# Expert block start-up: primed shift-row loads, credit on the shift semaphores, and a stricter count check in the wait helper

A Trainium2 kernel in raw Bass, reviewed for correctness before it was run.

## The reference

~~~python
import numpy as np
import jax
import jax.numpy as jnp
def _softmax(x, axis=-1):
    return jax.nn.softmax(x, axis=axis)
def _gelu(x):
    return jax.nn.gelu(x, approximate=True)
def _silu(x):
    return jax.nn.silu(x)
def _sigmoid(x):
    return jax.nn.sigmoid(x)
def _layernorm(x, axis=-1, eps=1e-05):
    m = jnp.mean(x, axis=axis, keepdims=True)
    v = jnp.var(x, axis=axis, keepdims=True)
    return (x - m) / jnp.sqrt(v + eps)
def _scatter_add(tgt, idx, src, axis=0):
    return tgt.at[idx].add(src)
def _segment_sum(src, seg, n):
    return jax.ops.segment_sum(src, seg, n)
kernel_name = 'mk_sandwich_d1_jaxref_r4_0585ee'
def setup_inputs(seed: int=0):
    np.random.seed(seed)
    _w = jnp.asarray
    def _L0_attn_setup():
        import jax, jax.numpy as jnp
        import numpy as np
        B, S, D, H = (4, 512, 256, 1024)
        EPS = 1e-12
        def _linear(x, W, b):
            return x @ W.T + b
        key = jax.random.key(seed)
        ks = jax.random.split(key, 14)
        s = lambda d: 1.0 / np.sqrt(d)
        return {'x': jax.random.normal(ks[0], (B, S, D), dtype=jnp.float32), 'Wq': jax.random.normal(ks[1], (D, D), dtype=jnp.float32) * s(D), 'bq': jax.random.normal(ks[2], (D,), dtype=jnp.float32) * 0.01, 'Wk': jax.random.normal(ks[3], (D, D), dtype=jnp.float32) * s(D), 'bk': jax.random.normal(ks[4], (D,), dtype=jnp.float32) * 0.01, 'Wv': jax.random.normal(ks[5], (D, D), dtype=jnp.float32) * s(D), 'bv': jax.random.normal(ks[6], (D,), dtype=jnp.float32) * 0.01, 'W1': jax.random.normal(ks[7], (D, D), dtype=jnp.float32) * s(D), 'b1': jax.random.normal(ks[8], (D,), dtype=jnp.float32) * 0.01, 'W2': jax.random.normal(ks[9], (H, D), dtype=jnp.float32) * s(D), 'b2': jax.random.normal(ks[10], (H,), dtype=jnp.float32) * 0.01, 'W3': jax.random.normal(ks[11], (D, H), dtype=jnp.float32) * s(H), 'b3': jax.random.normal(ks[12], (D,), dtype=jnp.float32) * 0.01}
    _L0_attn_in = _L0_attn_setup()
    def _L0_ffn_setup():
        import jax, jax.numpy as jnp
        import numpy as np
        D_MODEL = 256
        N_HEADS = 16
        N_EXPERTS = 8
        TOP_K = 2
        EXPERT_HIDDEN = D_MODEL * 4 // N_EXPERTS
        def layer_norm(x, g, b, eps=1e-05):
            mu = jnp.mean(x, axis=-1, keepdims=True)
            var = jnp.var(x, axis=-1, keepdims=True)
            return (x - mu) * jax.lax.rsqrt(var + eps) * g + b
        key = jax.random.key(seed)
        ks = jax.random.split(key, 12)
        s = 1.0 / np.sqrt(D_MODEL)
        return {'x': jax.random.normal(ks[0], (2, 512, D_MODEL), dtype=jnp.float32), 'Wq': jax.random.normal(ks[1], (D_MODEL, D_MODEL), dtype=jnp.float32) * s, 'Wk': jax.random.normal(ks[2], (D_MODEL, D_MODEL), dtype=jnp.float32) * s, 'Wv': jax.random.normal(ks[3], (D_MODEL, D_MODEL), dtype=jnp.float32) * s, 'Wo': jax.random.normal(ks[4], (D_MODEL, D_MODEL), dtype=jnp.float32) * s, 'g1': jnp.ones((D_MODEL,), jnp.float32), 'b1': jnp.zeros((D_MODEL,), jnp.float32), 'g2': jnp.ones((D_MODEL,), jnp.float32), 'b2': jnp.zeros((D_MODEL,), jnp.float32), 'Wg': jax.random.normal(ks[5], (D_MODEL, N_EXPERTS), dtype=jnp.float32) * s, 'W1': jax.random.normal(ks[6], (N_EXPERTS, D_MODEL, EXPERT_HIDDEN), dtype=jnp.float32) * s, 'W2': jax.random.normal(ks[7], (N_EXPERTS, EXPERT_HIDDEN, D_MODEL), dtype=jnp.float32) * (1.0 / np.sqrt(EXPERT_HIDDEN))}
    _L0_ffn_in = _L0_ffn_setup()
    _d = {'L0_attn_x': _L0_attn_in['x'], 'L0_attn_Wq': _L0_attn_in['Wq'], 'L0_attn_bq': _L0_attn_in['bq'], 'L0_attn_Wk': _L0_attn_in['Wk'], 'L0_attn_bk': _L0_attn_in['bk'], 'L0_attn_Wv': _L0_attn_in['Wv'], 'L0_attn_bv': _L0_attn_in['bv'], 'L0_attn_W1': _L0_attn_in['W1'], 'L0_attn_b1': _L0_attn_in['b1'], 'L0_attn_W2': _L0_attn_in['W2'], 'L0_attn_b2': _L0_attn_in['b2'], 'L0_attn_W3': _L0_attn_in['W3'], 'L0_attn_b3': _L0_attn_in['b3'], 'L0_ffn_Wq': _L0_ffn_in['Wq'], 'L0_ffn_Wk': _L0_ffn_in['Wk'], 'L0_ffn_Wv': _L0_ffn_in['Wv'], 'L0_ffn_Wo': _L0_ffn_in['Wo'], 'L0_ffn_g1': _L0_ffn_in['g1'], 'L0_ffn_b1': _L0_ffn_in['b1'], 'L0_ffn_g2': _L0_ffn_in['g2'], 'L0_ffn_b2': _L0_ffn_in['b2'], 'L0_ffn_Wg': _L0_ffn_in['Wg'], 'L0_ffn_W1': _L0_ffn_in['W1'], 'L0_ffn_W2': _L0_ffn_in['W2']}
    _x0 = _d['L0_attn_x']
    _d['L0_attn_x'] = jax.random.normal(jax.random.fold_in(jax.random.key(seed), 1), (4, 1024, 256), dtype=_x0.dtype)
    del _x0
    return _d
def reference(L0_attn_x, L0_attn_Wq, L0_attn_bq, L0_attn_Wk, L0_attn_bk, L0_attn_Wv, L0_attn_bv, L0_attn_W1, L0_attn_b1, L0_attn_W2, L0_attn_b2, L0_attn_W3, L0_attn_b3, L0_ffn_Wq, L0_ffn_Wk, L0_ffn_Wv, L0_ffn_Wo, L0_ffn_g1, L0_ffn_b1, L0_ffn_g2, L0_ffn_b2, L0_ffn_Wg, L0_ffn_W1, L0_ffn_W2):
    def _L0_attn_ref(x, Wq, bq, Wk, bk, Wv, bv, W1, b1, W2, b2, W3, b3):
        import jax, jax.numpy as jnp
        import numpy as np
        B, S, D, H = (4, 512, 256, 1024)
        EPS = 1e-12
        def _linear(x, W, b):
            return x @ W.T + b
        Q = _linear(x, Wq, bq)
        K = _linear(x, Wk, bk)
        V = _linear(x, Wv, bv)
        Q = Q / jnp.maximum(jnp.linalg.norm(Q, axis=2, keepdims=True), EPS)
        K = K / jnp.maximum(jnp.linalg.norm(K, axis=2, keepdims=True), EPS)
        sim = jnp.einsum('bqd,bkd->bqk', Q, K)
        attn = jax.nn.softmax(sim, axis=2)
        out = jnp.einsum('bqk,bkd->bqd', attn, V)
        h = jax.nn.relu(_linear(out, W1, b1))
        h = jax.nn.relu(_linear(h, W2, b2))
        return _linear(h, W3, b3)
    def _L0_ffn_ref(x, Wq, Wk, Wv, Wo, g1, b1, g2, b2, Wg, W1, W2):
        import jax, jax.numpy as jnp
        import numpy as np
        D_MODEL = 256
        N_HEADS = 16
        N_EXPERTS = 8
        TOP_K = 2
        EXPERT_HIDDEN = D_MODEL * 4 // N_EXPERTS
        def layer_norm(x, g, b, eps=1e-05):
            mu = jnp.mean(x, axis=-1, keepdims=True)
            var = jnp.var(x, axis=-1, keepdims=True)
            return (x - mu) * jax.lax.rsqrt(var + eps) * g + b
        B, S, D = x.shape
        H, dk = (N_HEADS, D // N_HEADS)
        xn = layer_norm(x, g1, b1)
        q = (xn @ Wq).reshape(B, S, H, dk).transpose(0, 2, 1, 3)
        k = (xn @ Wk).reshape(B, S, H, dk).transpose(0, 2, 1, 3)
        v = (xn @ Wv).reshape(B, S, H, dk).transpose(0, 2, 1, 3)
        scores = jnp.einsum('bhqd,bhkd->bhqk', q, k) / np.sqrt(dk)
        attn = jax.nn.softmax(scores, axis=-1)
        o = jnp.einsum('bhqk,bhkd->bhqd', attn, v)
        o = o.transpose(0, 2, 1, 3).reshape(B, S, D) @ Wo
        x = x + o
        xn2 = layer_norm(x, g2, b2)
        xf = xn2.reshape(B * S, D)
        gate = xf @ Wg
        topv, topi = jax.lax.top_k(gate, TOP_K)
        probs = jax.nn.softmax(topv, axis=-1)
        cw = jnp.sum(jax.nn.one_hot(topi, N_EXPERTS, dtype=xf.dtype) * probs[..., None], axis=1)
        h = jax.nn.relu(jnp.einsum('td,edh->teh', xf, W1))
        y = jnp.einsum('teh,ehd->ted', h, W2)
        moe = jnp.einsum('ted,te->td', y, cw).reshape(B, S, D)
        return x + moe
    x = L0_attn_x
    x = x + _layernorm(_L0_attn_ref(_layernorm(x, axis=-1), L0_attn_Wq, L0_attn_bq, L0_attn_Wk, L0_attn_bk, L0_attn_Wv, L0_attn_bv, L0_attn_W1, L0_attn_b1, L0_attn_W2, L0_attn_b2, L0_attn_W3, L0_attn_b3), axis=-1)
    x = x + _layernorm(_L0_ffn_ref(_layernorm(x, axis=-1), L0_ffn_Wq, L0_ffn_Wk, L0_ffn_Wv, L0_ffn_Wo, L0_ffn_g1, L0_ffn_b1, L0_ffn_g2, L0_ffn_b2, L0_ffn_Wg, L0_ffn_W1, L0_ffn_W2), axis=-1)
    return x
_drawn_inputs = setup_inputs
def setup_inputs(seed=0):
    import zlib
    import numpy as np
    out = dict(_drawn_inputs(seed))
    spreads = {'L0_ffn_g1': (1.0, 0.2),
     'L0_ffn_b1': (0.0, 0.1),
     'L0_ffn_g2': (1.0, 0.2),
     'L0_ffn_b2': (0.0, 0.1)}
    factors = {'L0_attn_bq': 31.812, 'L0_attn_bk': 64.0}
    for name, (base, spread) in spreads.items():
        noise = np.random.default_rng([zlib.crc32(name.encode()), seed]).standard_normal(out[name].shape)
        drawn = base * np.exp(spread * noise) if base else spread * noise
        out[name] = jnp.asarray(drawn.astype(out[name].dtype))
    for name, factor in factors.items():
        out[name] = (out[name] * factor).astype(out[name].dtype)
    return out
~~~

## The kernel before

This version passed the check below.

Parts that the change does not touch are left out, as marked.

~~~python
from contextlib import ExitStack
import concourse.bass as bass
from concourse import mybir
ACT = mybir.ActivationFunctionType
ALU = mybir.AluOpType
AX = mybir.AxisListType
F32 = mybir.dt.float32
F32R = mybir.dt.float32r
BF16 = mybir.dt.bfloat16
U32 = mybir.dt.uint32
P = 128
B, S, D = 4, 1024, 256
HID = 1024
NH, DK = 16, 16
NE, EH = 8, 128
T = S // P
K = D // P
HALF = 512
C = S // HALF
TH = T // C
M2 = HID // P
LN_EPS = 1e-5
NORM_FLOOR = 1e-24
PARTS = 3
STACK = 6 * DK
SHIFT_ROWS = 2
HPI = 4
VW = 32
LAST_M = 9
class Signal:
    def __init__(self, ctx, nc, name, per, credit=0):
        self.sem, self.per, self.credit = nc.alloc_semaphore(name), per, credit
    def at(self, b, n, more=0):
        n += self.credit
        assert n >= 0
        return b * self.per + more + n
def split_weights(nc, ident, mhalf, sources):
    with ExitStack() as ctx:
        stages = [ctx.enter_context(nc.sbuf_tensor(f"stage_{hi.name}", list(dram.shape), F32))
                  for dram, hi, lo in sources]
        loaded = [nc.alloc_semaphore(f"loaded_{hi.name}") for _, hi, _ in sources]
        hi_done = nc.alloc_semaphore(f"hi_done_from_{sources[0][1].name}")
        zeroed = nc.alloc_semaphore(f"ident_zeroed_{sources[0][1].name}")
        block = ctx.enter_context(nc.Block())
        @block.sync
        def _(sp):
            for (dram, hi, lo), stage, sem in zip(sources, stages, loaded):
                sp.dma_start(stage[:], dram).then_inc(sem, 16)
        @block.gpsimd
        def _(pool):
            if ident is not None:
                pool.memset(mhalf[:, :], -0.5)
                pool.memset(ident[:, :], 0.0).then_inc(zeroed, 1)
                pool.wait_ge(zeroed, 1)
                pool.affine_select(out=ident[:, :], in_=ident[:, :], compare_op=ALU.not_equal, fill=1.0,
                                   base=0, pattern=[[-1, P]], channel_multiplier=1)
        @block.scalar
        def _(act):
            for (dram, hi, lo), stage, sem in zip(sources, stages, loaded):
                act.wait_ge(sem, 16)
                act.activation(hi[:], stage[:], ACT.Copy).then_inc(hi_done, 1)
        @block.vector
        def _(dve):
            for n, ((dram, hi, lo), stage) in enumerate(zip(sources, stages)):
                dve.wait_ge(hi_done, n + 1)
                dve.tensor_tensor(lo[:], stage[:], hi[:].bitcast(F32), ALU.subtract)
class LayerNorm:
    def __init__(self, ctx, nc, name, mhalf):
        self.stats = ctx.enter_context(nc.sbuf_tensor(f"{name}_stats", [P, T, 6], F32))
        self.mean_var = ctx.enter_context(nc.sbuf_tensor(f"{name}_mean_var", [P, T, 2], F32))
        self.var_eps = ctx.enter_context(nc.sbuf_tensor(f"{name}_var_eps", [P, T], F32))
        self.rstd = ctx.enter_context(nc.sbuf_tensor(f"{name}_rstd", [P, T], F32))
        self.mhalf = mhalf
        self.stats_done = Signal(ctx, nc, f"{name}_stats_done", T)
        self.stats_seen = nc.alloc_semaphore(f"{name}_stats_seen")
        self.moments_done = Signal(ctx, nc, f"{name}_moments_done", T)
        self.eps_added = Signal(ctx, nc, f"{name}_eps_added", C)
        self.rstd_ready = Signal(ctx, nc, f"{name}_rstd_ready", C)
    def tile_stats(self, dve, b, t, src):
        dve.bn_stats(self.stats[:, t, :], src).then_inc(self.stats_done.sem, 1)
    def half_moments(self, dve, b, c):
        dve.wait_ge(self.stats_done.sem, self.stats_done.at(b, TH * c + TH))
        dve.sem_inc(self.stats_seen, 1)
        for t in range(TH * c, TH * c + TH):
            dve.bn_aggr(self.mean_var[:, t, :], self.stats[:, t, :]).then_inc(self.moments_done.sem, 1)
        dve.wait_ge(self.moments_done.sem, self.moments_done.at(b, TH * c + TH))
        dve.tensor_scalar(self.var_eps[:, TH * c:TH * c + TH], self.mean_var[:, TH * c:TH * c + TH, 1],
# ... lines 88 to 102 left out
def cosine_block(nc, outer, ident, mhalf, x, x1, weights, b_qk, b_v, b_1, b_2, b_3):
    wqk, wv, w1, w2, w3 = weights
    with ExitStack() as ctx:
        def sb(name, shape, dt=F32):
            return ctx.enter_context(nc.sbuf_tensor(name, shape, dt))
# ... lines 108 to 135 left out
        banks = ctx.enter_context(nc.psum_tensor("banks", [P, 8, HALF], F32))
        X, Y = 0, 4
        ln_in = LayerNorm(ctx, nc, "ln_in", mhalf)
        ln_out = LayerNorm(ctx, nc, "ln_out", mhalf)
        consts = nc.alloc_semaphore("consts_loaded")
        ones_set = nc.alloc_semaphore("v_ones_set")
# ... lines 142 to 161 left out
        NF = 2 * (T + K + M2)
# ... lines 163 to 176 left out
        CUT_P = [0, T]
# ... lines 178 to 544 left out
def expert_block(nc, ident, mhalf, x1, out, weights, wg_in, cols):
    wqk, wv, wo, w1, w2 = weights
    with ExitStack() as ctx:
        def sb(name, shape, dt=F32):
            return ctx.enter_context(nc.sbuf_tensor(name, shape, dt))
# ... lines 550 to 562 left out
        parts = sb("parts", [P, 2, PARTS, HALF], BF16)
        q_stack = sb("q_stack", [P, HPI, S], BF16)
        k_stack = sb("k_stack", [P, HPI, S], BF16)
        probs = sb("probs", [P, 4 * 4, HALF])
# ... lines 567 to 573 left out
        maxima = sb("maxima", [P, 2, T])
        neg = sb("neg", [T, 2, P])
        neg_hi = sb("neg_hi", [T, 2, P], BF16)
        neg_lo = sb("neg_lo", [T, 2, P], BF16)
        wg = sb("wg", [P, K, NE])
        col = {n: sb(f"norm_{n}", [P, K]) for n in cols}
        lane = sb("lane", [P, TH, NE])
        gate = sb("gate", [P, T, NE])
        top = sb("top", [P, T, 8])
        top_at = sb("top_at", [P, T, 8], U32)
        top_lane = sb("top_lane", [P, T, 2])
        gap = sb("gap", [P, T])
        gap_exp = sb("gap_exp", [P, T])
        gap_sum = sb("gap_sum", [P, T])
        share = sb("share", [P, T, 2])
        picked = sb("picked", [P, 2, TH, NE])
        weighted = sb("weighted", [P, 2, TH, NE])
        cw = sb("cw", [P, T, NE])
        cwT = sb("cwT", [TH * NE, C, P])
        banks = ctx.enter_context(nc.psum_tensor("banks_b", [P, 8, HALF], F32))
        X, Y = 0, 4
        ST, PV = 4, 6
        q_dram = nc.dram_tensor("q_parts", [B, D, PARTS, S], BF16).ap()
        k_dram = nc.dram_tensor("k_parts", [B, D, PARTS, S], BF16).ap()
        o_dram = nc.dram_tensor("o_parts", [B, NH, P, HALF], F32).ap()
        ln_z = LayerNorm(ctx, nc, "ln_z", mhalf)
        ln_a = LayerNorm(ctx, nc, "ln_a", mhalf)
        ln_m = LayerNorm(ctx, nc, "ln_m", mhalf)
        ln_o = LayerNorm(ctx, nc, "ln_o", mhalf)
        STEPS, STEP_GAP = 19, 6
        NST, NM, NMT = 2 * T, T + 1, NH * (T + 1)
        consts = nc.alloc_semaphore("b_consts_loaded")
        prepared = nc.alloc_semaphore("b_buffers_prepared")
        taken = {eng: nc.alloc_semaphore(f"wait_taken_{eng}") for eng in ("sp", "pool", "dve", "pe")}
        x1_loaded = [signal(f"b_x1_loaded{c}", 16) for c in range(C)]
        z_done = signal("z_done", T)
        a_normed = signal("a_normed", T)
        xT_ready = signal("b_xT_ready", 2 * K)
        f_done = signal("f_done", 2 * K)
        f_hi = signal("f_hi", 2 * K)
        f_lo = signal("f_lo", 2 * K, 2)
        NQ = 2 * K * C
        qk_ready = signal("b_qk_ready", NQ)
        part1_done = signal("part1_done", NQ)
        rest_done = signal("rest_done", NQ)
        part2_done = signal("part2_done", NQ)
        part3_done = signal("part3_done", NQ)
        parts_stored = [signal(f"parts_stored{n}", 16 * NQ // 2, 16) for n in range(2)]
        v_ready = signal("b_v_ready", T // 2)
        v_copied = signal("v_copied", T // 2)
        vh_ready = signal("vh_ready", NH)
        stack_loaded = [signal(f"stack_loaded{n}", 6 * 16 * NH // HPI) for n in range(HPI)]
        shift_loaded = [signal(f"shift_loaded{n}", 2 * 16 * NH // HPI) for n in range(HPI)]
        max_ready = signal("max_ready", NMT)
        max_read = signal("max_read", NMT, 2)
        neg_hi_done = signal("neg_hi_done", NH, 2)
        neg_lo_done = signal("neg_lo_done", NH, 2)
        st_ready = signal("st_ready", NH * NST)
        exp_done = signal("exp_done", NH * NST, 2)
        pv_done = signal("pv_done", 4 * NH, 8)
        o_copied = signal("o_copied", NH, 2)
        o_stored = [signal(f"o_stored{n}", 16 * NH // 2, 16) for n in range(2)]
        o_loaded = signal("o_loaded", C * 16 * 8)
        num_summed = signal("num_summed", C)
        den_summed = signal("den_summed", C)
        den_inverted = signal("b_den_inverted", C)
        o_divided = signal("o_divided", C)
        oT_hi = signal("b_oT_hi", C)
        oT_lo = signal("b_oT_lo", C)
        wo_ready = signal("wo_ready", T)
        x2_done = signal("x2_done", T)
        m_normed = signal("m_normed", T)
        xfT_ready = signal("xfT_ready", 2 * K)
        xf_done = signal("xf_done", 2 * K)
        xf_hi = signal("xf_hi", 2 * K)
        xf_lo = signal("xf_lo", 2 * K)
        gT_ready = signal("gT_ready", C)
        gT_copied = signal("gT_copied", C)
        gate_ready = signal("gate_ready", C)
        choose = signal("choose", STEPS * C)
        gap_exp_done = signal("gap_exp_done", C)
        cwT_ready = signal("cwT_ready", C)
        cwT_copied = signal("cwT_copied", C)
        cw_row_loaded = signal("cw_row_loaded", 16 * C)
        cw_spread = signal("cw_spread", C)
        up_ready = signal("up_ready", C * NE)
        up_done = signal("up_done", C * NE, C * NE)
        up_hi = signal("up_hi", C * NE)
        up_lo = signal("up_lo", C * NE)
        down_ready = signal("down_ready", T)
        y_done = signal("y_done", T, T)
        y_normed = signal("y_normed", T)
        out_done = signal("out_done", T)
        res_loaded = signal("res_loaded", 16 * C)
        out_stored = [signal(f"out_stored{c}", 16, 16) for c in range(C)]
        x1b = x1.rearrange("b (t p) d -> b p t d", p=P)
        outb = out.rearrange("b (t p) d -> b p t d", p=P)
        def m_index(q):
            return q if q < 2 else q + 1
        RING_0 = 2 * T + 1
        block = ctx.enter_context(nc.Block())
        @block.sync
        def _(sp):
            for n in cols:
                sp.dma_start(col[n][:, :], cols[n]).then_inc(consts, 16)
            sp.dma_start(wg[:, :, :], wg_in.rearrange("(k p) e -> p k e", p=P)).then_inc(consts, 16)
            def load_stack(b, slot, row):
                first = 0
                for part, many in ((0, 3), (1, 2), (2, 1)):
                    rows = slice(first, first + DK * many)
                    sp.dma_start(q_stack[rows, slot, :], q_dram[b, bass.ds(row, DK), part:part + 1, :]
                                 .rearrange("r p s -> p r s").to_broadcast([many, DK, S]))\
                        .then_inc(stack_loaded[slot].sem, 16)
                    sp.dma_start(k_stack[rows, slot, :], k_dram[b, bass.ds(row, DK), 0:many, :]
                                 .rearrange("r p s -> p r s")).then_inc(stack_loaded[slot].sem, 16)
                    first += DK * many
            def heads(b, i, last):
# ... lines 691 to 698 left out
            with sp.Fori(0, B) as b:
# ... lines 700 to 703 left out
                for n in range(NQ):
# ... lines 705 to 708 left out
                    if n == 2 * C - 1:
                        for u in range(2):
                            sp.wait_ge(parts_stored[u].sem, parts_stored[u].at(b, 16 * (n + 1) // 2))
                        sp.sem_inc(taken["sp"], 1)
                        for slot in range(HPI):
                            load_stack(b, slot, slot * DK)
                for u in range(2):
                    sp.wait_ge(parts_stored[u].sem, parts_stored[u].at(b, 16 * NQ // 2))
                sp.sem_inc(taken["sp"], 1)
                with sp.Fori(0, NH // HPI - 1) as i:
                    heads(b, i, False)
                heads(b, NH // HPI - 1, True)
                for u in range(2):
                    sp.wait_ge(o_stored[u].sem, o_stored[u].at(b, 16 * NH // 2))
                sp.sem_inc(taken["sp"], 1)
                for c in range(C):
                    if c > 0:
                        sp.wait_ge(oT_lo.sem, oT_lo.at(b, c))
                    for odd in range(2):
                        row = VW * (2 * c + odd)
                        for k in range(K):
                            some = o_dram[b, NH // K * k:NH // K * (k + 1)]
                            sp.dma_start(o_in[:, odd, k, :], some[:, row:row + DK, :]).then_inc(o_loaded.sem, 16)
                            sp.dma_start(o_in[:, 2 + odd, k, :], some[:, row + DK:row + DK + 1, :]
                                         .to_broadcast([NH // K, DK, HALF])).then_inc(o_loaded.sem, 16)
                for c in range(C):
                    sp.wait_ge(cwT_copied.sem, cwT_copied.at(b, c + 1))
                    if c > 0:
                        sp.wait_ge(cw_spread.sem, cw_spread.at(b, c))
                    sp.dma_start(cw_row[0:1, :].rearrange("o (r p) -> o r p", p=P), cwT[:, c, :])\
                        .then_inc(cw_row_loaded.sem, 16)
                for c in range(C):
                    if c > 0:
                        sp.wait_ge(out_done.sem, out_done.at(b, TH * c))
                    sp.dma_start(x_res[:, :, :], x1b[b, :, TH * c:TH * c + TH, :]).then_inc(res_loaded.sem, 16)
                for c in range(C):
                    sp.wait_ge(out_done.sem, out_done.at(b, TH * c + TH))
                    sp.dma_start(outb[b, :, TH * c:TH * c + TH, :], xn[:, TH * c:TH * c + TH, :])\
                        .then_inc(out_stored[c].sem, 16)
            for c in range(C):
                sp.wait_ge(out_stored[c].sem, out_stored[c].at(B - 1, 16))
        @block.gpsimd
        def _(pool):
            for sig in (neg_hi_done, neg_lo_done):
                pool.sem_inc(sig.sem, sig.credit)
            pool.memset(q_stack[96:P, :, :], 0.0).then_inc(prepared, 1)
            pool.memset(k_stack[96:P, :, :], 1.0).then_inc(prepared, 1)
            pool.wait_ge(prepared, 2)
            pool.memset(vh[:, :, :, :], 0.0).then_inc(prepared, 1)
            pool.wait_ge(prepared, 3)
            pool.memset(vh[:, :, :, DK:DK + 1], 1.0).then_inc(prepared, 1)
            pool.iota(lane[:, :, :], [[0, TH], [1, NE]], base=0, channel_multiplier=0,
                      allow_small_or_imprecise_dtypes=True).then_inc(prepared, 1)
            pool.wait_ge(prepared, 5)
            def negate_max(b, i, j, ring):
                slot = j % HPI
                pool.wait_ge(max_read.sem, max_read.at(b, ring, i * HPI * NM))
                before, turn = (slot + 2) % HPI, (j - 2) // HPI + 1
                pool.wait_ge(shift_loaded[before].sem, shift_loaded[before].at(b, 32 * turn, i * 32))
                pool.sem_inc(taken["pool"], 1)
                pool.tensor_copy(neg_hi[:, j % 2, :], neg[:, j % 2, :]).then_inc(neg_hi_done.sem, 1)
                pool.wait_ge(neg_hi_done.sem, neg_hi_done.at(b, j + 1, i * HPI))
                pool.tensor_tensor(neg_lo[:, j % 2, :], neg[:, j % 2, :], neg_hi[:, j % 2, :],
                                   ALU.subtract).then_inc(neg_lo_done.sem, 1)
                pool.wait_ge(neg_lo_done.sem, neg_lo_done.at(b, j + 1, i * HPI))
                pool.sem_inc(taken["pool"], 1)
                for row, src in ((STACK, neg_hi), (STACK + 1, neg_lo)):
                    pool.dma_start(q_stack[row:row + 1, slot, :].rearrange("o (t p) -> o t p", p=P),
                                   src[:, j % 2, :]).then_inc(shift_loaded[slot].sem, 16)
            def head_values(b, i, j):
                pool.wait_ge(pv_done.sem, pv_done.at(b, 4 * (j - 1), i * HPI * 4))
                pool.sem_inc(taken["pool"], 1)
                first = i * HPI * DK + j * DK
                pool.tensor_copy(vh[:, j % 2, :, 0:DK], v[:, :, bass.ds(first, DK)]).then_inc(vh_ready.sem, 1)
            def heads(b, i, last):
                for j in range(HPI):
                    if not (last and j == HPI - 1):
                        done = RING_0 + NM * j + (3 if not (last and j == HPI - 2) else 1)
                        negate_max(b, i, j + 1, done)
                        head_values(b, i, j + 1)
            with pool.Fori(0, B) as b:
                for c in range(C):
                    ln_z.half_rstd(pool, b, c)
                for c in range(C):
                    ln_a.half_rstd(pool, b, c)
                pool.wait_ge(v_copied.sem, v_copied.at(b, T // 2))
                head_values(b, 0, 0)
                negate_max(b, 0, 0, T + 1)
                with pool.Fori(0, NH // HPI - 1) as i:
                    heads(b, i, False)
                heads(b, NH // HPI - 1, True)
                for c in range(C):
                    ln_m.half_rstd(pool, b, c)
                for c in range(C):
                    pool.wait_ge(cw_row_loaded.sem, cw_row_loaded.at(b, 16 * (c + 1)))
                    if c > 0:
                        pool.wait_ge(up_done.sem, up_done.at(b, NE * c))
                    pool.sem_inc(taken["pool"], 1)
                    pool.partition_broadcast(cw_all, cw_row[0:1, :], channels=P).then_inc(cw_spread.sem, 1)
                for c in range(C):
                    ln_o.half_rstd(pool, b, c)
        @block.scalar
        def _(act):
            for sig in (exp_done, o_copied, *parts_stored, *o_stored):
                act.sem_inc(sig.sem, sig.credit)
            act.wait_ge(consts, 16 * (len(cols) + 1))
# ... lines 815 to 829 left out
                copy_o(b, i, HPI - 1)
            with act.Fori(0, B) as b:
                for n in range(2 * K):
                    c, k = divmod(n, K)
                    act.wait_ge(xT_ready.sem, xT_ready.at(b, n + 1))
                    act.wait_ge(f_lo.sem, f_lo.at(b, n - 1))
                    act.activation(f32[:, n % 2, :], banks[:, X + n, :], ACT.Identity, bias=col["b1"][:, k:k + 1],
                                   scale=col["g1"][:, k:k + 1]).then_inc(f_done.sem, 1)
                    act.wait_ge(f_done.sem, f_done.at(b, n + 1))
                    act.activation(xT[0][:, k, HALF * c:HALF * c + HALF], f32[:, n % 2, :], ACT.Copy)\
                        .then_inc(f_hi.sem, 1)
                for n in range(NQ):
                    scale = DK ** -0.5 if n // C % 2 == 0 else 1.0
                    act.wait_ge(qk_ready.sem, qk_ready.at(b, n + 1))
                    act.wait_ge(parts_stored[n % 2].sem, parts_stored[n % 2].at(b, 16 * (n // 2)))
                    act.activation(parts[:, n % 2, 0, :], banks[:, Y + n % 4, :], ACT.Copy, scale=scale)\
                        .then_inc(part1_done.sem, 1)
                    act.wait_ge(rest_done.sem, rest_done.at(b, n + 1))
                    act.activation(parts[:, n % 2, 1, :], f32[:, n % 2, :], ACT.Copy).then_inc(part2_done.sem, 1)
                for n in range(T // 2):
                    act.wait_ge(v_ready.sem, v_ready.at(b, n + 1))
                    act.activation(v[:, 2 * n:2 * n + 2, :], banks[:, X + n, :].rearrange("p (u d) -> p u d", u=2),
                                   ACT.Copy).then_inc(v_copied.sem, 1)
                with act.Fori(0, NH // HPI - 1) as i:
                    heads(b, i, False)
                heads(b, NH // HPI - 1, True)
                for c in range(C):
                    act.wait_ge(o_divided.sem, o_divided.at(b, c + 1))
                    act.activation(oT[0][:, c, :, :], o_in[:, 1, :, :], ACT.Copy).then_inc(oT_hi.sem, 1)
                for c in range(C):
                    for k in range(K):
                        n = K * c + k
                        act.wait_ge(xfT_ready.sem, xfT_ready.at(b, n + 1))
                        act.activation(xf32[:, k, :], banks[:, (X, Y)[c] + k, :], ACT.Identity,
                                       bias=col["b2"][:, k:k + 1], scale=col["g2"][:, k:k + 1]).then_inc(xf_done.sem, 1)
                        act.wait_ge(xf_done.sem, xf_done.at(b, n + 1))
                        act.activation(xfT[0][:, k, :], xf32[:, k, :], ACT.Copy).then_inc(xf_hi.sem, 1)
                    act.wait_ge(gT_ready.sem, gT_ready.at(b, c + 1))
                    if c > 0:
                        act.wait_ge(up_lo.sem, up_lo.at(b, NE * c))
                    act.activation(f32[0:NE, c, :], banks[0:NE, (X, Y)[c] + 2, :], ACT.Copy).then_inc(gT_copied.sem, 1)
                    act.wait_ge(choose.sem, choose.at(b, STEPS * c + STEP_GAP))
                    act.activation(gap_exp[:, TH * c:TH * c + TH], gap[:, TH * c:TH * c + TH], ACT.Exp)\
                        .then_inc(gap_exp_done.sem, 1)
                    for n in range(NE * c, NE * c + NE):
                        act.wait_ge(up_done.sem, up_done.at(b, n + 1))
                        act.activation(hidden[0][:, n % NE, :], f32[:, n % 2, :], ACT.Copy).then_inc(up_hi.sem, 1)
        @block.vector
        def _(dve):
            for sig in (f_lo, max_read, up_done, y_done):
                dve.sem_inc(sig.sem, sig.credit)
            dve.wait_ge(consts, 16 * (len(cols) + 1))
            dve.wait_ge(prepared, 5)
            def negated_maxima(b, i, head, done):
                step = done - 1
                dve.wait_ge(max_ready.sem, max_ready.at(b, done, i * HPI * NM))
                dve.wait_ge(neg_lo_done.sem, neg_lo_done.at(b, head - 1, i * HPI))
                dve.tensor_scalar(neg[:, head % 2, :], banks[0:T, 2 * (step % 2), 0:P], -1.0, None, ALU.mult)\
                    .then_inc(max_read.sem, 1)
            def tile_maximum(b, i, head, q, done):
                step = done - 1
                dve.wait_ge(max_ready.sem, max_ready.at(b, done, i * HPI * NM))
                dve.tensor_reduce(maxima[:, head % 2, q:q + 1], banks[:, 2 * (step % 2):2 * (step % 2) + 2, :],
                                  AX.XY, ALU.max).then_inc(max_read.sem, 1)
            def heads(b, i, last):
                for j in range(HPI):
                    base, more = RING_0 + NM * j, not (last and j >= HPI - 2)
                    for q in range(T):
                        if more:
                            tile_maximum(b, i, j + 2, q, base + m_index(q) + 1)
                        if q == 1 and not (last and j == HPI - 1):
                            negated_maxima(b, i, j + 1, base + (3 if more else 1))
            def attention_out(b, c):
                dve.wait_ge(o_loaded.sem, o_loaded.at(b, 16 * 8 * (c + 1)))
                dve.tensor_tensor(o_in[:, 2, :, :], o_in[:, 2, :, :], o_in[:, 3, :, :], ALU.add)\
                    .then_inc(den_summed.sem, 1)
                dve.tensor_tensor(o_in[:, 0, :, :], o_in[:, 0, :, :], o_in[:, 1, :, :], ALU.add)\
                    .then_inc(num_summed.sem, 1)
                dve.wait_ge(den_summed.sem, den_summed.at(b, c + 1))
                dve.reciprocal(o_in[:, 3, :, :], o_in[:, 2, :, :]).then_inc(den_inverted.sem, 1)
                dve.wait_ge(den_inverted.sem, den_inverted.at(b, c + 1))
                dve.wait_ge(num_summed.sem, num_summed.at(b, c + 1))
                dve.tensor_tensor(o_in[:, 1, :, :], o_in[:, 0, :, :], o_in[:, 3, :, :], ALU.mult)\
                    .then_inc(o_divided.sem, 1)
                dve.wait_ge(oT_hi.sem, oT_hi.at(b, c + 1))
                dve.tensor_tensor(oT[1][:, c, :, :], o_in[:, 1, :, :], oT[0][:, c, :, :].bitcast(F32), ALU.subtract)\
                    .then_inc(oT_lo.sem, 1)
            def second_residual(b, c):
                for t in range(TH * c, TH * c + TH):
                    dve.wait_ge(wo_ready.sem, wo_ready.at(b, t + 1))
                    dve.tensor_tensor(z[:, t, :], banks[:, (X, Y)[c] + t % 4, 0:D], z[:, t, :], ALU.add)\
                        .then_inc(x2_done.sem, 1)
                    dve.wait_ge(x2_done.sem, x2_done.at(b, t + 1))
                    ln_m.tile_stats(dve, b, t, z[:, t, :])
                ln_m.half_moments(dve, b, c)
            def expert_input(b, c):
                ln_m.wait_rstd(dve, b, c)
                for t in range(TH * c, TH * c + TH):
                    ln_m.normalise(dve, t, xn[:, t, :], z[:, t, :]).then_inc(m_normed.sem, 1)
            def expert_input_lo(b, c):
                for k in range(K):
                    dve.wait_ge(xf_hi.sem, xf_hi.at(b, K * c + k + 1))
                    dve.tensor_tensor(xfT[1][:, k, :], xf32[:, k, :], xfT[0][:, k, :].bitcast(F32), ALU.subtract)\
                        .then_inc(xf_lo.sem, 1)
            def choose_experts(b, c):
# ... lines 935 to 1008 left out
            with dve.Fori(0, B) as b:
# ... lines 1010 to 1027 left out
                for n in range(2 * K):
                    c, k = divmod(n, K)
                    half = slice(HALF * c, HALF * c + HALF)
                    dve.wait_ge(f_hi.sem, f_hi.at(b, n + 1))
                    dve.tensor_tensor(xT[1][:, k, half], f32[:, n % 2, :], xT[0][:, k, half].bitcast(F32),
                                      ALU.subtract).then_inc(f_lo.sem, 1)
                for n in range(NQ + 1):
                    if n < NQ:
                        scale = DK ** -0.5 if n // C % 2 == 0 else 1.0
                        if n < 2:
                            dve.wait_ge(f_lo.sem, f_lo.at(b, 2 * K))
                        dve.wait_ge(part1_done.sem, part1_done.at(b, n + 1))
                        dve.scalar_tensor_tensor(out=f32[:, n % 2, :], in0=banks[:, Y + n % 4, :], scalar=scale,
                                                 in1=parts[:, n % 2, 0, :], op0=ALU.mult, op1=ALU.subtract)\
                            .then_inc(rest_done.sem, 1)
                    if n > 0:
                        dve.wait_ge(part2_done.sem, part2_done.at(b, n))
                        dve.tensor_tensor(parts[:, (n - 1) % 2, 2, :], f32[:, (n - 1) % 2, :],
                                          parts[:, (n - 1) % 2, 1, :], ALU.subtract).then_inc(part3_done.sem, 1)
                for q in range(T):
                    tile_maximum(b, 0, 0, q, q + 1)
                negated_maxima(b, 0, 0, T + 1)
                for q in range(T):
                    tile_maximum(b, 0, 1, q, T + 1 + q + 1)
                with dve.Fori(0, NH // HPI - 1) as i:
                    heads(b, i, False)
                heads(b, NH // HPI - 1, True)
                attention_out(b, 0)
                attention_out(b, 1)
                second_residual(b, 0)
                expert_input(b, 0)
                second_residual(b, 1)
                expert_input_lo(b, 0)
                choose_experts(b, 0)
                weights_out(b, 0)
                expert_input(b, 1)
                expert_hidden(b, 0)
                expert_input_lo(b, 1)
                choose_experts(b, 1)
                block_rows(b, (0, 1))
                weights_out(b, 1)
                block_rows(b, (2, 3))
                ln_o.half_moments(dve, b, 0)
                expert_hidden(b, 1)
                block_output(b, 0)
                block_rows(b, range(TH, T))
                ln_o.half_moments(dve, b, 1)
                block_output(b, 1)
        @block.tensor
        def _(pe):
            for sig in (pv_done,):
                pe.sem_inc(sig.sem, sig.credit)
            pe.wait_ge(prepared, 5)
            def max_tile(b, i, head, q, done):
                slot, pair_of = head % HPI, (done - 1) % 2
                if q == 0:
                    pe.wait_ge(stack_loaded[slot].sem, stack_loaded[slot].at(b, 96 * (head // HPI + 1), i * 96))
                if done > 2:
                    pe.wait_ge(max_read.sem, max_read.at(b, done - 2, i * HPI * NM))
                for c in range(C):
                    mm = pe.matmul(banks[:, 2 * pair_of + c, :], q_stack[0:STACK, slot, P * q:P * q + P],
                                   k_stack[0:STACK, slot, HALF * c:HALF * c + HALF], start=True, stop=True)
                mm.then_inc(max_ready.sem, 1)
            def transpose_maxima(b, i, head, done, need):
                pe.wait_ge(max_read.sem, max_read.at(b, need, i * HPI * NM))
                pe.transpose(banks[0:T, 2 * ((done - 1) % 2), 0:P], maxima[:, head % 2, :], ident[:, :])\
                    .then_inc(max_ready.sem, 1)
            def transposed_scores(b, i, j, n):
                kt, c, slot = n // C, n % C, j
                if n == 0:
                    turn = 32 * (j // HPI + 1)
                    pe.wait_ge(shift_loaded[slot].sem, shift_loaded[slot].at(b, turn, i * 32))
                pe.wait_ge(exp_done.sem, exp_done.at(b, NST * j + n - 1, i * HPI * NST))
                rows = STACK + SHIFT_ROWS
                pe.matmul(banks[:, ST + n % 2, :], k_stack[0:rows, slot, P * kt:P * kt + P],
                          q_stack[0:rows, slot, HALF * c:HALF * c + HALF], start=True, stop=True)\
                    .then_inc(st_ready.sem, 1)
            def weigh_values(b, i, j, g):
                pe.wait_ge(exp_done.sem, exp_done.at(b, NST * j + 4 * g + 4, i * HPI * NST))
                if g == 0:
                    pe.wait_ge(vh_ready.sem, vh_ready.at(b, j + 1, i * HPI))
                    pe.wait_ge(o_copied.sem, o_copied.at(b, j - 1, i * HPI))
                for n in range(4 * g, 4 * g + 4):
                    kt, c = n // C, n % C
                    row = VW * (2 * c + kt % 2)
                    mm = pe.matmul(banks[row:row + VW, PV + j % 2, :], vh[:, j % 2, kt, :], probs[:, n, :],
                                   start=kt < 2, stop=kt >= T - 2)
                mm.then_inc(pv_done.sem, 1)
            def heads(b, i, last):
                for j in range(HPI):
                    base, more = RING_0 + NM * j, not (last and j >= HPI - 2)
                    for g in range(4):
                        tail = j == HPI - 1 and g == 3
                        transposed_scores(b, i, j, 4 * g)
                        if more:
                            max_tile(b, i, j + 2, 2 * g, base + m_index(2 * g) + 1)
                        transposed_scores(b, i, j, 4 * g + 1)
                        if g > 0:
                            weigh_values(b, i, j, g - 1)
                        elif j > 0:
                            weigh_values(b, i, j - 1, 3)
                        transposed_scores(b, i, j, 4 * g + 2)
                        if tail:
                            transposed_scores(b, i, j, 4 * g + 3)
                        if more:
# ... lines 1133 to 1203 left out
            with pe.Fori(0, B) as b:
# ... lines 1205 to 1239 left out
                for q in range(T):
                    max_tile(b, 0, 1, q, T + 1 + q + 1)
                with pe.Fori(0, NH // HPI - 1) as i:
                    heads(b, i, False)
                heads(b, NH // HPI - 1, True)
                pe.wait_ge(max_read.sem, max_read.at(b, NMT))
                pe.wait_ge(exp_done.sem, exp_done.at(b, NH * NST))
                pe.wait_ge(o_copied.sem, o_copied.at(b, NH))
                project_attention(b, 0)
                project_attention(b, 1)
# ... lines 1250 to 1260 left out
def build(nc, a, out):
    x = a["x"]
    x1 = nc.dram_tensor("x1_rows", [B, S, D], F32).ap()
    with ExitStack() as ctx:
        ident = ctx.enter_context(nc.sbuf_tensor("ident", [P, P], F32))
        mhalf = ctx.enter_context(nc.sbuf_tensor("minus_half", [P, 2 * T], F32))
        def rows(w):
            return w.rearrange("(k p) n -> p k n", p=P)
        def pair(inner, name, shape):
            return tuple(inner.enter_context(nc.sbuf_tensor(f"{name}_{part}", shape, F32R)) for part in ("hi", "lo"))
# ... lines 1271 to 1296 left out
def kernel(**inputs):
# ... lines 1298 to 1301 left out
    aps = {n: nc.dram_tensor(f"in_{n}", v.shape, F32, kind="ExternalInput").ap() for n, v in arrays.items()}
    out = nc.dram_tensor("out", [B, S, D], F32, kind="ExternalOutput").ap()
# ... lines 1304 to 1307 left out
~~~

## The change

Every wait built by `Signal.at` should ask for a positive count, so that no wait is met merely because its semaphore starts at zero. The only visible waits that asked for zero were those on `shift_loaded` for the first two heads, so slots 2 and 3 get a credit of 32. The credit is earned by real DMAs: the Pool engine zeroes `neg_hi` and copies it into rows 96 and 97 of those two `q_stack` slots before the batch loop. The `prepared` count rises from 5 to 6 to cover the extra memset.

~~~diff
--- before.py
+++ after.py
@@ -31,9 +31,9 @@
     def __init__(self, ctx, nc, name, per, credit=0):
         self.sem, self.per, self.credit = nc.alloc_semaphore(name), per, credit
     def at(self, b, n, more=0):
         n += self.credit
-        assert n >= 0
+        assert n > 0
         return b * self.per + more + n
 def split_weights(nc, ident, mhalf, sources):
     with ExitStack() as ctx:
         stages = [ctx.enter_context(nc.sbuf_tensor(f"stage_{hi.name}", list(dram.shape), F32))
@@ -622,9 +622,9 @@
         v_ready = signal("b_v_ready", T // 2)
         v_copied = signal("v_copied", T // 2)
         vh_ready = signal("vh_ready", NH)
         stack_loaded = [signal(f"stack_loaded{n}", 6 * 16 * NH // HPI) for n in range(HPI)]
-        shift_loaded = [signal(f"shift_loaded{n}", 2 * 16 * NH // HPI) for n in range(HPI)]
+        shift_loaded = [signal(f"shift_loaded{n}", 2 * 16 * NH // HPI, 32 * (n >= HPI - 2)) for n in range(HPI)]
         max_ready = signal("max_ready", NMT)
         max_read = signal("max_read", NMT, 2)
         neg_hi_done = signal("neg_hi_done", NH, 2)
         neg_lo_done = signal("neg_lo_done", NH, 2)
@@ -758,9 +758,14 @@
             pool.wait_ge(prepared, 3)
             pool.memset(vh[:, :, :, DK:DK + 1], 1.0).then_inc(prepared, 1)
             pool.iota(lane[:, :, :], [[0, TH], [1, NE]], base=0, channel_multiplier=0,
                       allow_small_or_imprecise_dtypes=True).then_inc(prepared, 1)
-            pool.wait_ge(prepared, 5)
+            pool.memset(neg_hi[:, :, :], 0.0).then_inc(prepared, 1)
+            pool.wait_ge(prepared, 6)
+            for slot in range(HPI - 2, HPI):
+                for row in (STACK, STACK + 1):
+                    pool.dma_start(q_stack[row:row + 1, slot, :].rearrange("o (t p) -> o t p", p=P),
+                                   neg_hi[:, slot % 2, :]).then_inc(shift_loaded[slot].sem, 16)
             def negate_max(b, i, j, ring):
                 slot = j % HPI
                 pool.wait_ge(max_read.sem, max_read.at(b, ring, i * HPI * NM))
                 before, turn = (slot + 2) % HPI, (j - 2) // HPI + 1
@@ -878,9 +883,9 @@
         def _(dve):
             for sig in (f_lo, max_read, up_done, y_done):
                 dve.sem_inc(sig.sem, sig.credit)
             dve.wait_ge(consts, 16 * (len(cols) + 1))
-            dve.wait_ge(prepared, 5)
+            dve.wait_ge(prepared, 6)
             def negated_maxima(b, i, head, done):
                 step = done - 1
                 dve.wait_ge(max_ready.sem, max_ready.at(b, done, i * HPI * NM))
                 dve.wait_ge(neg_lo_done.sem, neg_lo_done.at(b, head - 1, i * HPI))
@@ -1076,9 +1081,9 @@
         @block.tensor
         def _(pe):
             for sig in (pv_done,):
                 pe.sem_inc(sig.sem, sig.credit)
-            pe.wait_ge(prepared, 5)
+            pe.wait_ge(prepared, 6)
             def max_tile(b, i, head, q, done):
                 slot, pair_of = head % HPI, (done - 1) % 2
                 if q == 0:
                     pe.wait_ge(stack_loaded[slot].sem, stack_loaded[slot].at(b, 96 * (head // HPI + 1), i * 96))
~~~

## The check

The check is the build for the chip, then a run in the instruction-level simulator with its race detector on. The run must end, and the outputs must be finite and agree with the reference within bounds. The ways it can end:

A. it passes
B. a data race: two accesses to the same memory (SBUF, PSUM or DRAM) that nothing orders, a PSUM bank conflict among them
C. a semaphore race: a wait that different increments can meet, or an increment or clear that is not ordered with a wait and can change what the wait sees
D. deadlock or hang: instructions wait on each other for ever, whether the build finds the cycle, the simulator stops, or the run times out
E. NaN or inf turns up in an output or on the way
F. wrong values: finite, but they differ from the reference by more than the check allows
G. a read of memory that was never written or still holds another tile's data, or an access out of bounds
H. the build refuses the kernel: no space, an operand or instruction that the hardware rules do not allow, or a check of the builder such as low-precision accumulation
I. the chip stops the program with an error

## The review, before the run

**Semaphore `shift_loaded`, Pool side.** `per` is 2·16·16/4 = 128, which is four turns of 32 per slot per batch. `negate_max` waits on `before = (slot + 2) % HPI` with `turn = (j - 2) // HPI + 1`.
- For j=0, `before` is 2 and `turn` is 0, so the count is 0 + credit 32.
- For j=1, `before` is 3 and `turn` is 0, so the count is again 32.
- For j=2 and j=3, `before` is 0 and 1 with turn 1, so the count is 32 with no credit.
- For j=4, `before` is 2 with turn 1, so the count is 64: the priming pair plus head 2.
- At i=1, j=1 the wait is 32 + 32 = 64, which is priming plus head 3.
- In batch b, j=0 waits for 128b + 32, exactly what priming and b full batches leave.

Each of slots 2 and 3 receives two DMAs of 16, so the credit is really delivered. No `sem_inc` adds it a second time.

**Semaphore `shift_loaded`, PE side.** `transposed_scores` goes through the same `at`, so slots 2 and 3 wait for 64 in the first turn. Priming alone gives 32 and cannot satisfy that wait. The real DMAs for slot 2 are issued after Pool waited for 32 on slot 2 in `negate_max(b, 0, 0, ...)`. Those for slot 3 come after the j=1 wait. The two generations of increments therefore never mix.

**`neg_hi`.** The memset increments `prepared`, and `pool.wait_ge(prepared, 6)` precedes the priming DMAs. The slot 2 pair reads `neg_hi[:, 0, :]` and the slot 3 pair reads `neg_hi[:, 1, :]`. The first `tensor_copy` into half 0 follows the wait on `shift_loaded[2]`. The first into half 1 follows the wait on `shift_loaded[3]`. Both DMAs of each pair have finished by then, so no read is overtaken.

**`q_stack` rows 96 and 97.**
- `memset(q_stack[96:P])` is covered by `wait_ge(prepared, 2)` and the later wait, so the priming writes follow it.
- The real shift DMAs follow the priming ones through the waits above.
- `load_stack` may run unordered with priming, but it writes partitions 0–95 only. Its own DMAs already share columns across different partitions unordered, and that version passed.
- `max_tile` reads rows 0–95 only. For heads 2 and 3 it also comes after scores that waited on Pool work done after priming.

**`prepared`.** There are six increments, all from Pool: two `q_stack`/`k_stack` memsets, two `vh` memsets, the iota and the new memset. The waits at 2 and 3 are placed as before, and 6 needs all of them. DVE and PE ask for 6. Nothing Pool does before the sixth increment depends on another engine, so there is no cycle.

**Shapes and dtypes.** The DMA has the form already used in `negate_max`: a [1, 8, 128] view of a BF16 row from an [8, 128] BF16 source. No buffer or semaphore is added. The primed zeros equal what the memset left, and real shifts replace them before any score matmul reads them, so the numerics are unchanged.

**The stricter assertion.** This deserves the least trust, because it applies to every `Signal`, including those in code that is left out. Visible minima are positive:
- `f_lo.at(b, n - 1)`, `exp_done` at -1, `o_copied.at(b, j - 1)` and `neg_lo_done.at(b, head - 1)` all reach 1 with credit 2.
- `pv_done.at(b, 4 * (j - 1))` reaches 4.
- `parts_stored` at 0 reaches 16.
- `oT_lo`, `cw_spread`, `up_lo` and `out_done` at multiples of c are guarded by `if c > 0`.

Several credits are one step larger than a non-negative count would need, which suggests positive counts were already the convention. A zero count in `cosine_block` or another omitted part would stop the build.

**Smaller doubt.** The priming DMAs follow their wait with no `taken` increment, unlike those in `negate_max`. SP's loads after `oT_lo` also follow one wait directly, so this should be sound.

Chances: A 86%, B 3%, C 3%, D 2%, E 0.5%, F 1%, G 0.5%, H 3.5%, I 0.5%.

Forecast: A

## The result

The version passed the check.

## Which parts matter

Each of these was run through the same check:

- the change without its part at lines 762 to 762 (from `pool.wait_ge(prepared, 5)`) of the kernel before: deadlocked ("DeadlockException: Deadlock detected! / simulate(): machine quiescent with 6 timeline(s) still parked — deadlock: /   core 0 I-3076: parked on SemWait { wait: SyncWait { sync_type: semaphore, id: 110, ant_name: Some("ln_z_eps_added"), wait_mode: sem_ge_reg, wait_value: None, wait_reg: Some("Pool_tmp_3073") }, receive_overhead_ns: 35 }")
- the change without its part at lines 882 to 882 (from `dve.wait_ge(prepared, 5)`) of the kernel before: passed the check
- the change without its part at lines 1080 to 1080 (from `pe.wait_ge(prepared, 5)`) of the kernel before: passed the check

## Why

**Credit and priming balance.** The new credit is `32 * (n >= HPI - 2)`, and Pool issues two DMAs of 16 into each of slots 2 and 3. For head 0, `negate_max` computes `before` = 2 and `turn` = 0. Its wait becomes 0 + 32, which is exactly the priming pair.
- Head 1 does the same on slot 3.
- Head 4 waits on slot 2 for 64, which is priming plus head 2's pair.
- Batch b begins with a wait for 128b + 32, which is priming plus b full batches of 128.

PE uses the same `at`. Its first scores on slots 2 and 3 therefore wait for 64, and priming alone cannot satisfy that. A DMA count that did not match the credit would shift every later wait on the slot. That slip was not run.

**`neg_hi`.** Pool's `pool.wait_ge(prepared, 6)` needs all six increments, the new memset's among them, before the priming DMAs read `neg_hi`. The first `tensor_copy` into half 0 follows the wait for 32 on slot 2. The first into half 1 follows the wait for 32 on slot 3. So neither half is overwritten while a priming DMA may still read it. The memset and DMAs with a wait left at 5 were not run.

**Shift rows of `q_stack`.** The early memset of partitions 96 and up is complete before priming. The real shift DMAs for slots 2 and 3 are issued after the waits that cover priming. `load_stack` writes rows 0–95 only.

**What the Pool-part run shows.** Without that part, Pool's wait stays at 5 and the memset and priming DMAs are gone, while DVE and PE still ask for 6.
- On DVE, `dve.wait_ge(prepared, 6)` stands before the batch loop, so before any of its layer-norm work.
- On Pool, the wait at 5 is met by five increments, and the loop opens with `ln_z.half_rstd(pool, b, c)`.
- `prepared` can only reach 5, so DVE stays parked. Pool then waits for "ln_z_eps_added", the semaphore in the message. Its increment is in lines left out; `half_moments`, a DVE method that writes `var_eps`, is the evident source.

So Pool waits for DVE, and DVE waits for a sixth increment that nobody makes. The run stopped there, ahead of `negate_max`. It therefore proves that the sixth increment is needed once other engines wait for it. It does not reach the wait for 32 that would lack its priming DMAs.

**What the other two runs show.** With DVE or PE left at 5, the check still passes. In the printed code DVE touches `neg`, not `neg_hi`, and PE reads the shift rows after `shift_loaded`. The new memset comes last of the six on Pool, so a count of 5 still stands for the first five as long as Pool's increments arrive in program order. Each of those two raises alone is therefore not needed for the check. Leaving both at 5 together was not run.

**The assertion.** A zero `n + credit` in any call of `at`, left-out code included, would have stopped the build; counts written straight into `wait_ge` are not tested by it. The pass shows that no call reaching `at` has `n + credit` of 0 or less.

**Not settled.** The version before passed with waits of 0 on slots 2 and 3, so nothing shown says the priming mends a failure. The credit without the new assertion, and the assertion without the credit, were not run.

## On a chip

No run shown was on a chip. The DMA skill page says that the order of issue does not order DMAs and that only the full completion count shows the data has landed; the code waits for the full 32 before `neg_hi` is rewritten or the same shift rows are loaded again. Real timing, and whether every semaphore starts at zero as these counts assume, rest on nothing shown.

## The review in hindsight

The forecast was right. The deciding step was to count `shift_loaded` by head, trip and batch. "In batch b, j=0 waits for 128b + 32, exactly what priming and b full batches leave" closes the new semaphore arithmetic, and "Priming alone gives 32 and cannot satisfy that wait" closes the PE side.

Its count of `prepared`, "There are six increments, all from Pool", is what the Pool-part run bears out: with five increments and waits for 6, the machine stops. The review placed its least trust in the assertion over code left out, which the pass has since settled.

It recorded that DVE and PE ask for 6 but did not ask whether they need it. The printed code pointed to the answer: neither engine is seen to touch `neg_hi`, PE's reads of the shift rows sit behind `shift_loaded`, and the new memset is the last of Pool's six increments in program order. The two runs agree. This was an omission, not an error.

## What to carry to other kernels

When a semaphore gets a credit, check that exactly that many increments are really delivered, and recount each wait on every engine over the first trip, a later trip and the next outer iteration. When a start-up count is raised, find the added increment before accepting the raised waits: here, waits for 6 with only five increments deadlocked. The instruction named in a deadlock message may be a later victim, so look for an engine parked earlier in its own code.
